# A change to a kernel

A Trainium2 kernel in Tile for eight cores. Each change is traced through the code before it is run; then its result is given, and at the end why.

## The inputs

From the reference program:

~~~python
kernel_name = 'mk_adj_resnorm_d2_adj_256_572df4'
def setup_float32(seed: int = 0):
    np.random.seed(seed)
    _w = jnp.asarray
    def _rec_inputs():
        import jax
        import jax.numpy as jnp
        _gk = jax.random.key(0)
        x = -0.0002928 + 1 * jax.random.normal(jax.random.fold_in(_gk, 1), (16, 1024, 256), jnp.float32)
        _a = jax.random.bernoulli(jax.random.fold_in(_gk, 2), 0.015625, (1024, 1024))
        _a = jnp.logical_or(_a, jnp.swapaxes(_a, -1, -2))
        _a = jnp.logical_or(_a, jnp.eye(1024, dtype=bool))
        _af = _a.astype(jnp.float32)
        _af = _af * jax.random.uniform(jax.random.fold_in(_gk, 3), (1024, 1024), jnp.float32, 0.05, 5.06092)
        adj = _af
        return x, adj
    x, adj = _rec_inputs()
    def _L0_gnn_setup():
        import jax, jax.numpy as jnp
        import numpy as np
        HEADS = 4
        key = jax.random.key(0)
        k1, k2, k3 = jax.random.split(key, 3)
        B, N, C = (16, 1024, 256)
        x = jax.random.normal(k1, (B, N, C), dtype=jnp.float32)
        para = jnp.ones((1, C, 32, 32), dtype=jnp.float32)
        adj = jax.random.normal(k2, (N, N), dtype=jnp.float32)
        kv_w = jax.random.normal(k3, (C, 2 * C), dtype=jnp.float32) * 0.02
        return {'x': x, 'para': para, 'adj': adj, 'kv_w': kv_w}
    _L0_gnn_all = _L0_gnn_setup()
    _L0_gnn_in = {k: v for k, v in _L0_gnn_all.items() if k in ('para', 'kv_w', )}
    del _L0_gnn_all
    def _L1_gnn_setup():
        import jax, jax.numpy as jnp
        import numpy as np
        N = 6890
        B = 32
        IN_DIM = 256
        HID_DIM = 128
        def _make_adj(key):
            a = jax.random.uniform(key, (N, N), dtype=jnp.float32)
            a = (a < 0.001).astype(jnp.float32)
            a = jnp.maximum(a, a.T)
            deg = jnp.sum(a, axis=1, keepdims=True)
            return a / jnp.maximum(deg, 1.0)
        def _graph_conv(x, adj, w_loop, w_neigh, b):
            loop = jnp.einsum('bnd,dh->bnh', x, w_loop)
            neigh = jnp.einsum('nm,bmh->bnh', adj, jnp.einsum('bnd,dh->bnh', x, w_neigh))
            return loop + neigh + b
        key = jax.random.key(0)
        k = jax.random.split(key, 8)
        s1 = 1.0 / np.sqrt(IN_DIM)
        s2 = 1.0 / np.sqrt(HID_DIM)
        return {'x': jax.random.normal(k[0], (B, N, IN_DIM), dtype=jnp.float32), 'adj': _make_adj(k[1]), 'w1_loop': jax.random.normal(k[2], (IN_DIM, HID_DIM), dtype=jnp.float32) * s1, 'w1_neigh': jax.random.normal(k[3], (IN_DIM, HID_DIM), dtype=jnp.float32) * s1, 'b1': jnp.zeros((HID_DIM,), dtype=jnp.float32), 'w2_loop': jax.random.normal(k[4], (HID_DIM, IN_DIM), dtype=jnp.float32) * s2, 'w2_neigh': jax.random.normal(k[5], (HID_DIM, IN_DIM), dtype=jnp.float32) * s2, 'b2': jnp.zeros((IN_DIM,), dtype=jnp.float32)}
    _L1_gnn_all = _L1_gnn_setup()
    _L1_gnn_in = {k: v for k, v in _L1_gnn_all.items() if k in ('w1_loop', 'w1_neigh', 'b1', 'w2_loop', 'w2_neigh', 'b2', )}
    del _L1_gnn_all
    return {
        "x": x,
        "adj": adj,
        "L0_gnn_para": _L0_gnn_in["para"],
        "L0_gnn_kv_w": _L0_gnn_in["kv_w"],
        "L1_gnn_w1_loop": _L1_gnn_in["w1_loop"],
        "L1_gnn_w1_neigh": _L1_gnn_in["w1_neigh"],
        "L1_gnn_b1": _L1_gnn_in["b1"],
        "L1_gnn_w2_loop": _L1_gnn_in["w2_loop"],
        "L1_gnn_w2_neigh": _L1_gnn_in["w2_neigh"],
        "L1_gnn_b2": _L1_gnn_in["b2"],
    }
def setup_inputs():
    return {k: jnp.asarray(v).astype(jnp.bfloat16) for k, v in setup_float32(0).items()}
~~~

## The kernel

This version passes the check below.

~~~python
import concourse.bass as bass
import concourse.tile as tile
from concourse import mybir
from concourse.libnrt import (
    PhysicalAddress,
    get_dma_mask_from_physical,
    logical_to_physical_core_id,
)
from concourse.masks import make_identity
_N_CORES = 8
F32 = mybir.dt.float32
BF16 = mybir.dt.bfloat16
F16 = mybir.dt.float16
ACT = mybir.ActivationFunctionType
ALU = mybir.AluOpType
NB = 2
N = 1024
C = 256
REC_LO = 1e-30
REC_HI = 1e26
def input_shard_spec():
    return {"x": (("core_a", "core_b", "hbm"), None, None)}
class Background:
    def __init__(self):
        self.gens = []
        self.ready = {}
        self.t = 0.0
        self.hold = None
    def push(self, gen):
        self.gens.append(gen)
        self.ready[id(gen)] = self.t
    def _advance(self, gen):
        try:
            kind, ns = next(gen)
        except StopIteration:
            self.gens.remove(gen)
            self.hold = None
            return
        if kind != "gap":
            self.t += ns
        self.hold = gen if kind == "hold" else None
        self.ready[id(gen)] = self.t + (ns if kind == "gap" else 0)
    def fill(self, until):
        while self.t < until:
            gen = self.hold or next((g for g in self.gens if self.ready[id(g)] <= self.t), None)
            if gen is None:
                return
            self._advance(gen)
    def finish(self, gen):
        while gen in self.gens:
            ready = [g for g in self.gens if self.ready[id(g)] <= self.t]
            if self.hold:
                self._advance(self.hold)
            elif gen in ready:
                self._advance(gen)
            elif ready:
                self._advance(ready[0])
            else:
                self.t = min(self.ready[id(g)] for g in self.gens)
    def flush(self):
        while self.gens:
            self.finish(self.gens[0])
def kernel(tc: tile.TileContext, ins: dict, outs: list) -> None:
    nc = tc.nc
    x, adj = ins["x"], ins["adj"]
    out = outs[0]
    kscale = (1.0 + 1e-06) / (8.0 + 1e-06)
    from contextlib import ExitStack
    with ExitStack() as ctx:
        const = ctx.enter_context(tc.sbuf_pool(name="const", bufs=1))
        keep = ctx.enter_context(tc.sbuf_pool(name="keep", bufs=1))
        psum = ctx.enter_context(tc.psum_pool(name="psum", bufs=3))
        ctx.enter_context(tc.manual_schedule(engines={mybir.EngineType.PE}))
        bg = Background()
        pid = nc.sync.partition_id()
        nc.scalar.preload_act_table(ACT.Exp)
        xT = [keep.tile([128, 2, N], BF16, name=f"xT{b}") for b in range(NB)]
        x_nat = [keep.tile([128, 8, C], BF16, name=f"xn{b}") for b in range(NB)]
        adj_n = keep.tile([128, 8, N], BF16, name="adj_n")
        adjT = keep.tile([128, 8, N], BF16, name="adjT")
        para = const.tile([128, 2, N], BF16, name="para")
        kvw = const.tile([128, 2, 2 * C], BF16, name="kvw")
        w1n = const.tile([128, 2, 128], BF16, name="w1n")
        w1l = const.tile([128, 2, 128], BF16, name="w1l")
        w2n = const.tile([128, C], BF16, name="w2n")
        w2l = const.tile([128, C], BF16, name="w2l")
        b1b = const.tile([128, 1], BF16, name="b1b")
        b1 = const.tile([128, 1], F32, name="b1")
        b2p = const.tile([128, C], BF16, name="b2p")
        ones = const.tile([128, 128], BF16, name="ones")
        ident = const.tile([128, 128], BF16, name="ident")
        mhalf = const.tile([128, 8], F32, name="mhalf")
        adj_v = adj[:, :].rearrange("(t p) m -> p t m", p=128)
        nc.sync.dma_start_transpose(out=xT[0][:], in_=x[0])
        nc.sync.dma_start(out=kvw[:], in_=ins["L0_gnn_kv_w"][:, :].rearrange("(k p) m -> p k m", p=128))
        for t in range(0, 8, 4):
            nc.sync.dma_start(out=adj_n[:, t:t + 4, 0:512], in_=adj_v[:, t:t + 4, 0:512])
        nc.sync.dma_start(out=x_nat[0][:], in_=x[0].rearrange("(t p) c -> p t c", p=128))
        pv_ = ins["L0_gnn_para"][:, :, :, :].rearrange("a (k p) h w -> p (a k) (h w)", p=128)
        nc.sync.dma_start(out=para[:], in_=pv_)
        nc.sync.dma_start(out=adj_n[:, :, 512:1024], in_=adj_v[:, :, 512:1024])
        nc.sync.dma_start_transpose(out=xT[1][:], in_=x[1])
        nc.sync.dma_start(out=x_nat[1][:], in_=x[1].rearrange("(t p) c -> p t c", p=128))
        nc.vector.memset(ones[:], 1.0)
        nc.gpsimd.memset(mhalf[:], -0.5)
        make_identity(nc, ident[:])
        nc.sync.dma_start(out=w1n[:], in_=ins["L1_gnn_w1_neigh"][:, :].rearrange("(k p) m -> p k m", p=128))
        nc.sync.dma_start(out=w1l[:], in_=ins["L1_gnn_w1_loop"][:, :].rearrange("(k p) m -> p k m", p=128))
        nc.sync.dma_start(out=w2n[:], in_=ins["L1_gnn_w2_neigh"][:, :])
        nc.sync.dma_start(out=w2l[:], in_=ins["L1_gnn_w2_loop"][:, :])
        nc.sync.dma_start(out=b1b[:], in_=ins["L1_gnn_b1"][:].unsqueeze(1))
        nc.gpsimd.memset(b2p[:], 0.0)
        nc.sync.dma_start(out=b2p[0:1, :], in_=ins["L1_gnn_b2"][:].unsqueeze(0))
        nc.gpsimd.tensor_copy(out=b1[:], in_=b1b[:])
        nc.sync.dma_start_transpose(out=adjT[:], in_=adj[:, :])
        c_bc = [keep.tile([128, 512 if b == 0 else N], F32, name=f"cbc{b}") for b in range(NB)]
        nbias = [keep.tile([128, 8], F32, name=f"nb{b}") for b in range(NB)]
        kT = [keep.tile([128, 2, N], BF16, name=f"kT{b}") for b in range(NB)]
        qT = [keep.tile([128, 2, N], BF16, name=f"qT{b}") for b in range(NB)]
        vA = [keep.tile([128, 8, 4, 65], BF16, name=f"vA{b}") for b in range(NB)]
        recs = [keep.tile([128, 8, 4], F32, name=f"recs{b}") for b in range(NB)]
        for b in range(NB):
            nc.gpsimd.memset(vA[b][:, :, :, 64:65], 1.0)
        ph = ctx.enter_context(tc.sbuf_pool(name="ph", bufs=2))
        wgp = ctx.enter_context(tc.sbuf_pool(name="wgp", bufs=9))
        pp = ctx.enter_context(tc.sbuf_pool(name="pp", bufs=17))
        l1 = ctx.enter_context(tc.sbuf_pool(name="l1", bufs=1))
        stage = nc.dram_tensor("stage", [8, NB, N * C], BF16)
        def wtile(shape, dt=F32):
            return psum.tile(shape, dt, tag="w", name="w", bufs=2)
        def stile(shape):
            return psum.tile(shape, F32, tag="s", name="s")
        def evac(eng, out, in_):
            if eng == "a":
                nc.scalar.activation(out=out, in_=in_, func=ACT.Copy)
            else:
                nc.vector.tensor_copy(out=out, in_=in_)
        cps = {}
        def nb_part(b):
            w2 = wtile([128, 8])
            for t in range(8):
                for k in range(2):
                    nc.tensor.matmul(w2[:, t:t + 1], lhsT=xT[b][:, k, t * 128:(t + 1) * 128], rhs=ones[:, 0:1],
                                     start=(k == 0), stop=(k == 1))
            nc.vector.tensor_scalar(out=nbias[b][:], in0=w2[:], scalar1=-1.0 / 512.0, scalar2=None, op0=ALU.mult)
        def c_part(b, h, w):
            for k in range(2):
                nc.tensor.matmul(w, lhsT=ones[:], rhs=xT[b][:, k, h * 512:(h + 1) * 512], start=(k == 0), stop=(k == 1))
        def cstats(b):
            nb_part(b)
            yield "pe", 500
            for h in range(2):
                w = wtile([128, 512])
                c_part(b, h, w[:])
                nc.vector.tensor_copy(out=c_bc[b][:, h * 512:(h + 1) * 512], in_=w[:])
                yield "pe", 525
        def k_part(b, kc, h, w):
            for k in range(2):
                nc.tensor.matmul(w, lhsT=kvw[:, k, kc * 128:(kc + 1) * 128], rhs=xT[b][:, k, h * 512:(h + 1) * 512],
                                 start=(k == 0), stop=(k == 1))
        def v_part(b, t, w):
            for k in range(2):
                nc.tensor.matmul(w, lhsT=xT[b][:, k, t * 128:(t + 1) * 128], rhs=kvw[:, k, C:2 * C],
                                 start=(k == 0), stop=(k == 1))
        def v_evac(b, t0, t1_, w, eng):
            evac(eng, vA[b][:, t0:t1_, :, 0:64], w.rearrange("p t (h d) -> p t h d", h=4))
        def kproj(b):
            for kc in range(2):
                for h in range(2):
                    w = wtile([128, 512])
                    k_part(b, kc, h, w[:])
                    evac("v", kT[b][:, kc, h * 512:(h + 1) * 512], w[:])
                    yield "pe", 525
        def vproj(b):
            for g in range(4):
                w = wtile([128, 2, C])
                for j in range(2):
                    v_part(b, g * 2 + j, w[:, j, :])
                v_evac(b, g * 2, g * 2 + 2, w[:], "v")
                yield "pe", 525
        wg = {}
        def wg_unit(b, h, u, sub_eng):
            th = ph.tile([128, 2, 512], F16, name="th", bufs=3)
            if h is None:
                nc.scalar.activation(out=th[:].rearrange("p a m -> p (a m)"), in_=c_bc[b][:], func=ACT.Tanh,
                                     bias=nbias[b][:, u:u + 1], scale=1.0 / 512.0)
                aj = adj_n[:, u, :].rearrange("p (a m) -> p a m", a=2)
            else:
                src = cps[b][:, 0:512] if h == 0 else c_bc[b][:]
                for j in range(2):
                    nc.scalar.activation(out=th[:, j, :], in_=src, func=ACT.Tanh,
                                         bias=nbias[b][:, 2 * u + j:2 * u + j + 1], scale=1.0 / 512.0)
                aj = adj_n[:, 2 * u:2 * u + 2, h * 512:(h + 1) * 512]
            thi = th[:].bitcast(mybir.dt.uint16)
            nc.vector.tensor_scalar(out=thi, in0=thi, scalar1=0x7FFF, scalar2=None, op0=ALU.bitwise_and)
            if sub_eng == "p":
                nc.gpsimd.tensor_scalar(out=th[:], in0=th[:], scalar1=1.0, scalar2=-1.0, op0=ALU.mult, op1=ALU.add)
            else:
                nc.vector.tensor_scalar(out=th[:], in0=th[:], scalar1=1.0, scalar2=None, op0=ALU.subtract)
            g = wgp.tile([128, 2, 512], BF16, name="wgt")
            nc.vector.tensor_tensor(out=g[:], in0=th[:], in1=aj, op=ALU.mult)
            for j in range(2):
                if h is None:
                    wg[b, j, u] = g[:, j, :]
                else:
                    wg[b, h, 2 * u + j] = g[:, j, :]
        def wg_units(b, h, sub_eng):
            for u in range(8 if h is None else 4):
                wg_unit(b, h, u, sub_eng)
                act(1100)
                yield "gap", 1500
        def g_evac(b, h, ct, w):
            tmp = ph.tile([128, 512], BF16, name="gtmp", bufs=1)
            nc.vector.tensor_tensor(out=tmp[:], in0=w, in1=para[:, ct, h * 512:(h + 1) * 512], op=ALU.mult)
            nc.vector.tensor_scalar(out=qT[b][:, ct, h * 512:(h + 1) * 512], in0=tmp[:], scalar1=-1.0, scalar2=0.0,
                                    op0=ALU.mult, op1=ALU.max)
        def gpart(b, h):
            for ct in range(2):
                w = wtile([128, 512])
                for t in range(8):
                    nc.tensor.matmul(w[:], lhsT=x_nat[b][:, t, ct * 128:(ct + 1) * 128], rhs=wg[b, h, t],
                                     start=(t == 0), stop=(t == 7))
                    if t % 2:
                        yield "hold", 525
                g_evac(b, h, ct, w[:])
            for t in range(8):
                wg.pop((b, h, t))
            flags.add(("g", b, h))
        def chain(*gens):
            for g in gens:
                yield from g
        flags = set()
        def after(f0, f1, gen):
            while f0 not in flags or f1 not in flags:
                yield "gap", 300
            yield from gen
        pre = {}
        Pt = {}
        sched = {"act": 0.0, "done": []}
        def act(ns):
            sched["act"] = max(sched["act"], bg.t) + ns
        def step(b, h, pr, mt):
            s = stile([128, 2, 512])
            for i in range(2):
                nc.tensor.matmul(s[:, i, :], lhsT=kT[b][i * 64:(i + 1) * 64, pr, mt * 128:(mt + 1) * 128],
                                 rhs=qT[b][i * 64:(i + 1) * 64, pr, h * 512:(h + 1) * 512], start=True, stop=True)
            p = pp.tile([128, 2, 512], BF16, name="p")
            nc.scalar.activation(out=p[:], in_=s[:], func=ACT.Exp, scale=float(kscale))
            Pt[b, h, pr, mt] = p
            if len(sched["done"]) >= 3:
                bg.t = max(bg.t, sched["done"][-3])
            bg.t += 263 if mt % 2 == 0 else 480
            sched["act"] = max(sched["act"], bg.t + 150) + 904
            sched["done"].append(sched["act"])
        def pre_tile(b, h):
            if (b, h) not in pre:
                pre[b, h] = l1.tile([128, 4, C], BF16, name="pre", bufs=2)
            return pre[b, h]
        def pv_norm(b, h, pr, i, w, j0, j1):
            rec = recs[b][:, (h * 2 + pr) * 2 + i, j0:j1]
            nc.vector.reciprocal(out=rec, in_=w[:, j0:j1, 64])
            c0 = pr * 128 + i * 64
            nc.vector.tensor_tensor(out=pre_tile(b, h)[:, j0:j1, c0:c0 + 64], in0=w[:, j0:j1, 0:64],
                                    in1=rec.unsqueeze(2).to_broadcast([128, j1 - j0, 64]), op=ALU.mult)
        def pv(b, h, pr):
            yield "gap", 1300
            ps = [Pt.pop((b, h, pr, mt)) for mt in range(8)]
            for i in range(2):
                w = wtile([128, 4, 65])
                for j in range(4):
                    for mt in range(8):
                        nc.tensor.matmul(w[:, j, :], lhsT=ps[mt][:, i, j * 128:(j + 1) * 128],
                                         rhs=vA[b][:, mt, pr * 2 + i, :], start=(mt == 0), stop=(mt == 7))
                    yield "hold", 290
                pv_norm(b, h, pr, i, w, 0, 4)
            flags.add(("pv", b, h, pr))
        def ln_stats(src, j0, j1, eps, mv, rs):
            n = j1 - j0
            st = l1.tile([128, 4, 6], F32, name="st", bufs=4)
            ve = l1.tile([128, 4], F32, name="ve", bufs=4)
            for j in range(n):
                nc.vector.bn_stats(out=st[:, j, :], in_=src[:, j, :])
            for j in range(n):
                nc.vector.bn_aggr(out=mv[:, j0 + j, :], in_=st[:, j, :])
            nc.vector.tensor_scalar(out=ve[:, 0:n], in0=mv[:, j0:j1, 1], scalar1=float(eps), scalar2=None, op0=ALU.add)
            nc.gpsimd.tensor_tensor(out=rs[:, j0:j1], in0=ve[:, 0:n], in1=mhalf[:, 0:n], op=ALU.pow)
        y3 = {}
        t1 = {}
        yT = {}
        hT = {}
        uT = {}
        def l1_tiles(b):
            if b not in yT:
                yT[b] = l1.tile([128, 2, N], BF16, name="yT", bufs=2)
                t1[b] = l1.tile([128, 8, 128], BF16, name="t1", bufs=2)
                hT[b] = l1.tile([128, N], BF16, name="h1T", bufs=2)
                uT[b] = l1.tile([128, N], BF16, name="uT", bufs=2)
                for h in range(2):
                    y3[b, h] = l1.tile([128, 4, C], BF16, name="y3", bufs=4)
        def front_stats(b, h, tail):
            p = pre_tile(b, h)
            mv = l1.tile([128, 4, 2], F32, name="mva", bufs=4)
            rs = l1.tile([128, 4], F32, name="rsa", bufs=4)
            add_eng = nc.vector if tail else nc.gpsimd
            step_ = 2 if tail else 4
            for j0 in range(0, 4, step_):
                j1 = j0 + step_
                add_eng.tensor_tensor(out=p[:, j0:j1, :], in0=p[:, j0:j1, :], in1=x_nat[b][:, h * 4 + j0:h * 4 + j1, :],
                                      op=ALU.add)
                ln_stats(p[:, j0:j1, :], j0, j1, 1e-5, mv, rs)
            return p, mv, rs
        def l1_front(b, h, tail=False):
            l1_tiles(b)
            step_ = 2 if tail else 4
            yield "gap", 1000
            cb = guard_count(b, h)
            p, mv, rs = front_stats(b, h, tail)
            yield "gap", 1500
            ci = guard_flag(cb)
            yield "gap", 5000
            fallback(b, h, ci, p, mv, rs)
            ys = {}
            for j0 in range(0, 4, step_):
                y = l1.tile([128, step_, C], BF16, name="y%d" % step_, bufs=2 if tail else 1)
                for j in range(step_):
                    nc.vector.tensor_scalar(out=y[:, j, :], in0=p[:, j0 + j, :], scalar1=mv[:, j0 + j, 0:1],
                                            scalar2=rs[:, j0 + j:j0 + j + 1], op0=ALU.subtract, op1=ALU.mult)
                ys[j0] = y
            yield "gap", 2000
            for j0 in range(0, 4, step_):
                j1 = j0 + step_
                y = ys[j0]
                w = wtile([128, 2, step_ * 128], BF16)
                for ct in range(2):
                    for j in range(step_):
                        nc.tensor.transpose(w[:, ct, j * 128:(j + 1) * 128], y[:, j, ct * 128:(ct + 1) * 128], ident[:])
                n0 = (h * 4 + j0) * 128
                evac("a" if tail else "v", yT[b][:, :, n0:n0 + step_ * 128], w[:])
                nc.gpsimd.tensor_scalar(out=y3[b, h][:, j0:j1, :], in0=y[:], scalar1=3.0, scalar2=0.0, op0=ALU.mult, op1=ALU.add)
                yield "pe", 150 * step_
            yield "gap", 1500
            for j0 in range(0, 4, step_):
                j1 = j0 + step_
                w = wtile([128, step_, 128])
                for j in range(step_):
                    t = h * 4 + j0 + j
                    for k in range(2):
                        nc.tensor.matmul(w[:, j, :], lhsT=yT[b][:, k, t * 128:(t + 1) * 128], rhs=w1n[:, k, :],
                                         start=(k == 0), stop=(k == 1))
                evac("v", t1[b][:, h * 4 + j0:h * 4 + j1, :], w[:])
                yield "pe", 150 * step_
            flags.add(("front", b, h))
            yield "gap", 1300
        def h1_a(b, h, w):
            for mt in range(4):
                nc.tensor.matmul(w, lhsT=t1[b][:, mt, :], rhs=adjT[:, mt, h * 512:(h + 1) * 512],
                                 start=(mt == 0), stop=False)
                yield "hold", 263
            if h == 0:
                for k in range(2):
                    nc.tensor.matmul(w, lhsT=w1l[:, k, :], rhs=yT[b][:, k, 0:512], start=False, stop=False)
                yield "hold", 525
        def h1_b(b, h, w):
            if h == 1:
                for k in range(2):
                    nc.tensor.matmul(w, lhsT=w1l[:, k, :], rhs=yT[b][:, k, 512:1024], start=False, stop=False)
                yield "hold", 525
            for mt in range(4, 8):
                nc.tensor.matmul(w, lhsT=t1[b][:, mt, :], rhs=adjT[:, mt, h * 512:(h + 1) * 512],
                                 start=False, stop=(mt == 7))
                yield "hold", 263
        def h1_relu(b, h, w, eng):
            sl = slice(h * 512, (h + 1) * 512)
            if eng == "a":
                nc.scalar.activation(out=hT[b][:, sl], in_=w, func=ACT.Relu, bias=b1[:, 0:1])
            else:
                nc.vector.tensor_scalar(out=hT[b][:, sl], in0=w, scalar1=b1[:, 0:1], scalar2=0.0, op0=ALU.add, op1=ALU.max)
        hn = {}
        def h1_tr(b, h, eng):
            if b not in hn:
                hn[b] = l1.tile([128, 8, 128], BF16, name="h1n", bufs=2)
            wt = wtile([128, 4, 128], BF16)
            for j in range(4):
                t = h * 4 + j
                nc.tensor.transpose(wt[:, j, :], hT[b][:, t * 128:(t + 1) * 128], ident[:])
            evac(eng, hn[b][:, h * 4:(h + 1) * 4, :], wt[:])
            yield "pe", 280
        def u_part(b, h, eng):
            w = wtile([128, 512])
            for mt in range(8):
                nc.tensor.matmul(w[:], lhsT=hn[b][:, mt, :], rhs=adjT[:, mt, h * 512:(h + 1) * 512],
                                 start=(mt == 0), stop=(mt == 7))
                yield "hold", 263
            evac(eng, uT[b][:, h * 512:(h + 1) * 512], w[:])
        def l1_mid(b):
            for h in range(2):
                w = wtile([128, 512])
                yield from h1_a(b, h, w[:])
                yield from h1_b(b, h, w[:])
                h1_relu(b, h, w[:], "v")
            yield "gap", 1300
            for h in range(2):
                yield from h1_tr(b, h, "v")
            yield "gap", 1300
            for h in range(2):
                yield from u_part(b, h, "v")
        zt = {}
        def z_pre(b, t, w):
            nc.tensor.matmul(w, lhsT=ones[:], rhs=b2p[:].unsqueeze(1).to_broadcast([128, 2, C]), start=True, stop=False)
            for j in range(2):
                nc.tensor.matmul(w[:, j, :], lhsT=hT[b][:, (t + j) * 128:(t + j + 1) * 128], rhs=w2l[:], start=False, stop=False)
        def l1_back(b, t, w, tail=False):
            for j in range(2):
                nc.tensor.matmul(w[:, j, :], lhsT=uT[b][:, (t + j) * 128:(t + j + 1) * 128], rhs=w2n[:], start=False,
                                 stop=(j == 1))
            r = l1.tile([128, 2, C], F32, name="r", bufs=3)
            nc.vector.scalar_tensor_tensor(out=r[:], in0=w, scalar=0.0, in1=y3[b, t // 4][:, t % 4:t % 4 + 2, :],
                                           op0=ALU.max, op1=ALU.add)
            mv = l1.tile([128, 2, 2], F32, name="mvb", bufs=4)
            rs = l1.tile([128, 2], F32, name="rsb", bufs=4)
            ln_stats(r[:], 0, 2, 4e-5, mv, rs)
            o = l1.tile([128, 2, C], BF16, name="o", bufs=4)
            if tail:
                nm = l1.tile([128, 2], F32, name="nm", bufs=4)
                nc.vector.scalar_tensor_tensor(out=nm[:], in0=mv[:, :, 0], scalar=-1.0, in1=rs[:], op0=ALU.mult, op1=ALU.mult)
            for j in range(2):
                if tail:
                    nc.scalar.activation(out=o[:, j, :], in_=r[:, j, :], func=ACT.Identity, scale=rs[:, j:j + 1],
                                         bias=nm[:, j:j + 1])
                else:
                    nc.vector.tensor_scalar(out=o[:, j, :], in0=r[:, j, :], scalar1=mv[:, j, 0:1], scalar2=rs[:, j:j + 1],
                                            op0=ALU.subtract, op1=ALU.mult)
            send(b, t, 2, o)
        def guard_count(b, h):
            ok = l1.tile([128, 16], BF16, name="ok", bufs=2)
            ok2 = l1.tile([128, 16], BF16, name="ok2", bufs=2)
            cnt = l1.tile([128, 1], F32, name="cnt", bufs=2)
            cb = l1.tile([128, 1], BF16, name="cb", bufs=2)
            rv = recs[b][:, h * 4:(h + 1) * 4, :].rearrange("p a c -> p (a c)")
            nc.vector.tensor_scalar(out=ok[:], in0=rv, scalar1=REC_LO, scalar2=None, op0=ALU.is_ge)
            nc.vector.scalar_tensor_tensor(out=ok2[:], in0=rv, scalar=REC_HI, in1=ok[:], op0=ALU.is_le, op1=ALU.mult)
            nc.vector.tensor_reduce(out=cnt[:], in_=ok2[:], op=ALU.add, axis=mybir.AxisListType.X)
            nc.vector.tensor_copy(out=cb[:], in_=cnt[:])
            return cb
        def guard_flag(cb):
            ci = l1.tile([128, 1], mybir.dt.int32, name="ci", bufs=2)
            w = wtile([128, 1])
            nc.tensor.matmul(w[:], lhsT=ones[:], rhs=cb[:], start=True, stop=True)
            nc.vector.tensor_copy(out=ci[:], in_=w[:])
            return ci
        def fallback(b, h, ci, p, mv, rs):
            ET = mybir.EngineType
            val = nc.values_load(ci[0:1, 0:1], engines=[ET.PE, ET.Activation, ET.DVE, ET.Pool, ET.SP])
            q_ = qT[b][:].rearrange("p a n -> p (a n)")
            k_ = kT[b][:].rearrange("p a n -> p (a n)")
            v_ = vA[b][:].rearrange("p t a d -> p t (a d)")
            p_ = p[:].rearrange("p t c -> p (t c)")
            with tc.If(val < 128 * 16):
                with tc.For_i(0, 8) as it:
                    j, pr = it // 2, it % 2
                    fq = l1.tile([128, 128], BF16, name="fq", bufs=1)
                    fk = l1.tile([128, N], BF16, name="fk", bufs=1)
                    fv = l1.tile([128, 8, 130], BF16, name="fv", bufs=1)
                    nc.vector.tensor_copy(out=fq[:], in_=q_[:, bass.ds(pr * N + j * 128 + h * 512, 128)])
                    nc.vector.tensor_copy(out=fk[:], in_=k_[:, bass.ds(pr * N, N)])
                    nc.vector.tensor_copy(out=fv[:], in_=v_[:, :, bass.ds(pr * 130, 130)])
                    for i in range(2):
                        s = stile([128, N])
                        for hh in range(2):
                            nc.tensor.matmul(s[:, hh * 512:(hh + 1) * 512],
                                             lhsT=fq[i * 64:(i + 1) * 64, :],
                                             rhs=fk[i * 64:(i + 1) * 64, hh * 512:(hh + 1) * 512],
                                             start=True, stop=True)
                        mx = l1.tile([128, 1], F32, name="fmx", bufs=1)
                        nc.vector.tensor_reduce(out=mx[:], in_=s[:], op=ALU.max, axis=mybir.AxisListType.X)
                        nc.vector.tensor_scalar(out=mx[:], in0=mx[:], scalar1=-float(kscale), scalar2=None, op0=ALU.mult)
                        scr = l1.tile([128, 2 * N], BF16, name="scr", bufs=1)
                        fe, ft = scr[:, 0:N], scr[:, N:2 * N].rearrange("p (t c) -> p t c", t=8)
                        den = l1.tile([128, 1], F32, name="fden", bufs=1)
                        nc.scalar.activation(out=fe, in_=s[:], func=ACT.Exp, scale=float(kscale), bias=mx[:, 0:1],
                                             accum_out=den[:])
                        nc.vector.reciprocal(out=den[:], in_=den[:])
                        wt = wtile([128, 8, 128], BF16)
                        for mt in range(8):
                            nc.tensor.transpose(wt[:, mt, :], fe[:, mt * 128:(mt + 1) * 128], ident[:])
                        nc.vector.tensor_copy(out=ft, in_=wt[:])
                        wo = wtile([128, 64])
                        for mt in range(8):
                            nc.tensor.matmul(wo[:], lhsT=ft[:, mt, :], rhs=fv[:, mt, i * 65:i * 65 + 64],
                                             start=(mt == 0), stop=(mt == 7))
                        nc.vector.tensor_scalar(out=p_[:, bass.ds(j * C + pr * 128 + i * 64, 64)], in0=wo[:],
                                                scalar1=den[:, 0:1], scalar2=None, op0=ALU.mult)
                nc.vector.tensor_tensor(out=p[:], in0=p[:], in1=x_nat[b][:, h * 4:(h + 1) * 4, :], op=ALU.add)
                ln_stats(p[:], 0, 4, 1e-5, mv, rs)
        def l1_rest(b):
            yield from l1_mid(b)
            for t in range(0, 8, 2):
                w = wtile([128, 2, C])
                z_pre(b, t, w[:])
                yield "hold", 525
                l1_back(b, t, w[:])
                yield "pe", 263
        cc = ctx.enter_context(tc.collective(replica_groups=[list(range(8))], shared_outs=[stage[:]], sems=8))
        state = {"entered": False, "n": 0}
        def send(b, t0, nt, o):
            sem = cc.sems[state["n"]]
            state["n"] += 1
            lo, hi = t0 * 128, (t0 + nt) * 128
            sv = stage[:, b, lo * C:hi * C]
            ov = out[:, :, :].rearrange("(r b) n c -> b r n c", b=2)[b]
            nc.sync.dma_start(out=ov[0, lo:hi].rearrange("(t p) c -> p t c", p=128), in_=o[:])
            for arm in tc.SwitchCoreId([mybir.EngineType.Pool], n=256):
                par = arm.node_id_4 & 1
                rank = arm.logical % 8
                base = arm.logical % 128 - rank
                root = logical_to_physical_core_id(base, par, trn_type="TRN2")
                if rank == 0:
                    if not state["entered"]:
                        cc.wait_entry_barrier(synchronizes=[stage[:]])
                    total = 0
                    for r in range(1, 8):
                        ps = logical_to_physical_core_id(base + r, par, trn_type="TRN2")
                        total += get_dma_mask_from_physical(ps, root).bit_count()
                    cc.wait_inc(sem, total, acquire=[sv])
                else:
                    pa = PhysicalAddress.from_phys(root, node_id=arm.node_id_4)
                    cc.remote_dma(sv[rank].rearrange("(t p c) -> p t c", p=128, c=C), o[:], remote_sem=sem,
                                  pid=pa.pnc, routing_id=pa.rid,
                                  dma_engine_mask=get_dma_mask_from_physical(arm.pa.phys, root))
            state["entered"] = True
            with tc.If(pid == 0):
                nc.sync.dma_start(out=ov[1:8, lo:hi].rearrange("r (p f) c -> p r (f c)", p=128),
                                  in_=sv[1:8].rearrange("r (p f) -> p r f", p=128))
        def drain(g):
            for _ in g:
                pass
        junk = const.tile([128, 512], BF16, name="junk")
        nc.vector.memset(junk[:], 1.0)
        wm = stile([128, N])
        def warm(n):
            for _ in range(n):
                nc.tensor.matmul(wm[:, 0:256], lhsT=junk[:, 0:128], rhs=junk[:, 0:256], start=True, stop=True)
        warm(15)
        wc = stile([128, N])
        cps[0] = wc
        c_part(0, 0, wc[:, 0:512])
        nb_part(0)
        c_part(0, 1, wc[:, 512:1024])
        warm(4)
        nc.vector.tensor_copy(out=c_bc[0][:], in_=wc[:, 512:1024])
        wk = [None, None]
        for kc in range(2):
            wk[kc] = stile([128, N])
            for h in range(2):
                k_part(0, kc, h, wk[kc][:, h * 512:(h + 1) * 512])
        for u in range(4):
            wg_unit(0, 0, u, "v")
        for kc in range(2):
            evac("a", kT[0][:, kc, :], wk[kc][:])
        wgs = [wtile([128, 512]) for _ in range(2)]
        wv = [None, None]
        for u in range(4):
            for t in (2 * u, 2 * u + 1):
                for ct in range(2):
                    nc.tensor.matmul(wgs[ct][:], lhsT=x_nat[0][:, t, ct * 128:(ct + 1) * 128], rhs=wg[0, 0, t],
                                     start=(t == 0), stop=(t == 7))
            if u == 3:
                break
            if u >= 1:
                wv[u - 1] = stile([128, 4, C])
                for j in range(4):
                    v_part(0, (u - 1) * 4 + j, wv[u - 1][:, j, :])
        for ct in range(2):
            g_evac(0, 0, ct, wgs[ct][:])
        for g in range(2):
            v_evac(0, g * 4, g * 4 + 4, wv[g][:], "a")
        gA = chain(wg_units(0, 1, "v"), gpart(0, 1))
        gB = chain(cstats(1), wg_units(1, None, "p"), gpart(1, 0))
        gB2 = chain(kproj(1), vproj(1))
        gC = after(("g", 1, 0), ("g", 1, 0), gpart(1, 1))
        bg.push(gA)
        bg.push(gB)
        bg.push(gB2)
        need = {(0, 1, 0): [gA], (1, 0, 0): [gB, gB2], (1, 1, 0): [gC]}
        order = [(b, h, pr) for b in range(NB) for h in range(2) for pr in range(2)]
        last = order[-1]
        for (b, h, pr) in order:
            for g in need.get((b, h, pr), []):
                bg.finish(g)
            for mt in range(8):
                step(b, h, pr, mt)
                if mt % 2:
                    bg.fill(max(sched["done"][-2], bg.t + 1500))
            if (b, h, pr) != last:
                bg.push(pv(b, h, pr))
            if pr == 1 and (b, h) != (1, 1):
                bg.push(after(("pv", b, h, 0), ("pv", b, h, 1), l1_front(b, h)))
            if (b, h, pr) == (0, 1, 1):
                bg.push(gC)
                bg.push(after(("front", 0, 0), ("front", 0, 1), l1_rest(0)))
        bg.flush()
        b, h, pr = last
        ps = [Pt.pop((b, h, pr, mt)) for mt in range(8)]
        wl = [wtile([128, 4, 65]) for _ in range(2)]
        for mt in range(8):
            for i in range(2):
                for j in range(4):
                    nc.tensor.matmul(wl[i][:, j, :], lhsT=ps[mt][:, i, j * 128:(j + 1) * 128],
                                     rhs=vA[b][:, mt, pr * 2 + i, :], start=(mt == 0 and j == 0), stop=(mt == 7 and j == 3))
        for j0 in (0, 2):
            for i in range(2):
                pv_norm(b, h, pr, i, wl[i], j0, j0 + 2)
        wh = stile([128, N])
        for h in range(2):
            drain(h1_a(1, h, wh[:, h * 512:(h + 1) * 512]))
        drain(l1_front(1, 1, tail=True))
        for h in range(2):
            drain(h1_b(1, h, wh[:, h * 512:(h + 1) * 512]))
            h1_relu(1, h, wh[:, h * 512:(h + 1) * 512], "va"[h])
        drain(h1_tr(1, 0, "v"))
        drain(h1_tr(1, 1, "a"))
        drain(u_part(1, 0, "a"))
        drain(u_part(1, 1, "a"))
        zs = [stile([128, 4, C]) for _ in range(2)]
        for t in range(0, 8, 2):
            z_pre(1, t, zs[t // 4][:, t % 4:t % 4 + 2, :])
        for t in range(0, 8, 2):
            l1_back(1, t, zs[t // 4][:, t % 4:t % 4 + 2, :], tail=True)
~~~

## The check

Each version is built for the chip and then run in the instruction-level simulator with its race detector on. The run must end, and the outputs must be finite and agree with the reference within bounds. A version can fail by a data race, a semaphore race, a deadlock, NaN or inf, wrong values, a read of memory that it has not written, or a refusal by the build. The simulator fills memory that was never written with NaN and refuses most reads of bytes that still belong to an earlier tile. Tile gives a tile its slot at its first write; tiles of one tag take their slots in the order in which the code first writes them, while other ready work may be reordered; a deadlock over slots is found when the kernel is built. The race detector takes semaphore waits and drains, with what follows from them, as order. Queue order serves between TensorE's matmuls and transposes, except in the row-tile case below; on another engine it does not order a compute instruction's write after an earlier compute instruction's read, whatever the distance. It also counts as data races, when nothing orders them, two engines on one PSUM bank and 32-partition quadrant, reads included; two matmuls from different row tiles of one tiling mode into one bank and quadrant; and two Pool instructions in which different Q7 cores both read or both write the same 16 partitions, the cores being counted from each operand's start partition. A wait on an engine's compute instruction covers its earlier compute instructions. Most reads of SBUF or PSUM bytes last written under another tensor's name are refused, padding included.

## Change 1, to the kernel above

~~~diff
--- before.py
+++ after.py
@@ -26,8 +26,8 @@
         self.ready = {}
         self.t = 0.0
         self.hold = None
-    def push(self, gen):
-        self.gens.append(gen)
+    def push(self, gen, first=False):
+        self.gens.insert(0 if first else len(self.gens), gen)
         self.ready[id(gen)] = self.t
     def _advance(self, gen):
         try:
@@ -59,7 +59,11 @@
                 self.t = min(self.ready[id(g)] for g in self.gens)
     def flush(self):
         while self.gens:
-            self.finish(self.gens[0])
+            gen = self.hold or next((g for g in self.gens if self.ready[id(g)] <= self.t), None)
+            if gen is None:
+                self.t = min(self.ready[id(g)] for g in self.gens)
+            else:
+                self._advance(gen)
 def kernel(tc: tile.TileContext, ins: dict, outs: list) -> None:
     nc = tc.nc
     x, adj = ins["x"], ins["adj"]
@@ -301,11 +305,10 @@
             p = pre_tile(b, h)
             mv = l1.tile([128, 4, 2], F32, name="mva", bufs=4)
             rs = l1.tile([128, 4], F32, name="rsa", bufs=4)
-            add_eng = nc.vector if tail else nc.gpsimd
             step_ = 2 if tail else 4
             for j0 in range(0, 4, step_):
                 j1 = j0 + step_
-                add_eng.tensor_tensor(out=p[:, j0:j1, :], in0=p[:, j0:j1, :], in1=x_nat[b][:, h * 4 + j0:h * 4 + j1, :],
+                nc.vector.tensor_tensor(out=p[:, j0:j1, :], in0=p[:, j0:j1, :], in1=x_nat[b][:, h * 4 + j0:h * 4 + j1, :],
                                       op=ALU.add)
                 ln_stats(p[:, j0:j1, :], j0, j1, 1e-5, mv, rs)
             return p, mv, rs
@@ -315,9 +318,9 @@
             yield "gap", 1000
             cb = guard_count(b, h)
             p, mv, rs = front_stats(b, h, tail)
-            yield "gap", 1500
+            yield "gap", 1000
             ci = guard_flag(cb)
-            yield "gap", 5000
+            yield "gap", 2500
             fallback(b, h, ci, p, mv, rs)
             ys = {}
             for j0 in range(0, 4, step_):
@@ -326,7 +329,7 @@
                     nc.vector.tensor_scalar(out=y[:, j, :], in0=p[:, j0 + j, :], scalar1=mv[:, j0 + j, 0:1],
                                             scalar2=rs[:, j0 + j:j0 + j + 1], op0=ALU.subtract, op1=ALU.mult)
                 ys[j0] = y
-            yield "gap", 2000
+            yield "gap", 1400
             for j0 in range(0, 4, step_):
                 j1 = j0 + step_
                 y = ys[j0]
@@ -338,7 +341,7 @@
                 evac("a" if tail else "v", yT[b][:, :, n0:n0 + step_ * 128], w[:])
                 nc.gpsimd.tensor_scalar(out=y3[b, h][:, j0:j1, :], in0=y[:], scalar1=3.0, scalar2=0.0, op0=ALU.mult, op1=ALU.add)
                 yield "pe", 150 * step_
-            yield "gap", 1500
+            yield "gap", 1000
             for j0 in range(0, 4, step_):
                 j1 = j0 + step_
                 w = wtile([128, step_, 128])
@@ -350,7 +353,7 @@
                 evac("v", t1[b][:, h * 4 + j0:h * 4 + j1, :], w[:])
                 yield "pe", 150 * step_
             flags.add(("front", b, h))
-            yield "gap", 1300
+            yield "gap", 1000
         def h1_a(b, h, w):
             for mt in range(4):
                 nc.tensor.matmul(w, lhsT=t1[b][:, mt, :], rhs=adjT[:, mt, h * 512:(h + 1) * 512],
@@ -581,6 +584,7 @@
         bg.push(gA)
         bg.push(gB)
         bg.push(gB2)
+        bg.push(gC)
         need = {(0, 1, 0): [gA], (1, 0, 0): [gB, gB2], (1, 1, 0): [gC]}
         order = [(b, h, pr) for b in range(NB) for h in range(2) for pr in range(2)]
         last = order[-1]
@@ -592,37 +596,52 @@
                 if mt % 2:
                     bg.fill(max(sched["done"][-2], bg.t + 1500))
             if (b, h, pr) != last:
-                bg.push(pv(b, h, pr))
+                bg.push(pv(b, h, pr), first=True)
             if pr == 1 and (b, h) != (1, 1):
-                bg.push(after(("pv", b, h, 0), ("pv", b, h, 1), l1_front(b, h)))
+                bg.push(after(("pv", b, h, 0), ("pv", b, h, 1), l1_front(b, h)), first=True)
             if (b, h, pr) == (0, 1, 1):
-                bg.push(gC)
                 bg.push(after(("front", 0, 0), ("front", 0, 1), l1_rest(0)))
+        def last_pv():
+            b, h, pr = last
+            yield "gap", 700
+            ps = [Pt.pop((b, h, pr, mt)) for mt in range(8)]
+            wl = stile([128, 2, 512])
+            wl = [wl[:, i, 0:260].rearrange("p (t d) -> p t d", d=65) for i in range(2)]
+            for mt in range(8):
+                for i in range(2):
+                    for j in range(4):
+                        nc.tensor.matmul(wl[i][:, j, :], lhsT=ps[mt][:, i, j * 128:(j + 1) * 128],
+                                         rhs=vA[b][:, mt, pr * 2 + i, :], start=(mt == 0 and j == 0),
+                                         stop=(mt == 7 and j == 3))
+                yield "pe", 290
+            for j0 in (0, 2):
+                for i in range(2):
+                    pv_norm(b, h, pr, i, wl[i], j0, j0 + 2)
+            flags.add(("pv", b, h, pr))
+        def tail():
+            wh = stile([128, N])
+            for h in range(2):
+                yield from h1_a(1, h, wh[:, h * 512:(h + 1) * 512])
+            while ("front", 1, 1) not in flags:
+                yield "gap", 200
+            yield "gap", 600
+            for h in range(2):
+                yield from h1_b(1, h, wh[:, h * 512:(h + 1) * 512])
+                h1_relu(1, h, wh[:, h * 512:(h + 1) * 512], "va"[h])
+            yield "gap", 400
+            for h in range(2):
+                yield from h1_tr(1, h, "va"[h])
+            yield "gap", 600
+            zs = [stile([128, 4, C]) for _ in range(2)]
+            for h in range(2):
+                yield from u_part(1, h, "a")
+                for t in range(h * 4, h * 4 + 4, 2):
+                    z_pre(1, t, zs[t // 4][:, t % 4:t % 4 + 2, :])
+                yield "pe", 1050
+            for t in range(0, 8, 2):
+                l1_back(1, t, zs[t // 4][:, t % 4:t % 4 + 2, :], tail=True)
+                yield "pe", 263
+        bg.push(after(("front", 1, 0), ("front", 1, 0), tail()), first=True)
+        bg.push(after(("pv", 1, 1, 0), ("pv", 1, 1, 1), l1_front(1, 1, tail=True)), first=True)
+        bg.push(last_pv(), first=True)
         bg.flush()
-        b, h, pr = last
-        ps = [Pt.pop((b, h, pr, mt)) for mt in range(8)]
-        wl = [wtile([128, 4, 65]) for _ in range(2)]
-        for mt in range(8):
-            for i in range(2):
-                for j in range(4):
-                    nc.tensor.matmul(wl[i][:, j, :], lhsT=ps[mt][:, i, j * 128:(j + 1) * 128],
-                                     rhs=vA[b][:, mt, pr * 2 + i, :], start=(mt == 0 and j == 0), stop=(mt == 7 and j == 3))
-        for j0 in (0, 2):
-            for i in range(2):
-                pv_norm(b, h, pr, i, wl[i], j0, j0 + 2)
-        wh = stile([128, N])
-        for h in range(2):
-            drain(h1_a(1, h, wh[:, h * 512:(h + 1) * 512]))
-        drain(l1_front(1, 1, tail=True))
-        for h in range(2):
-            drain(h1_b(1, h, wh[:, h * 512:(h + 1) * 512]))
-            h1_relu(1, h, wh[:, h * 512:(h + 1) * 512], "va"[h])
-        drain(h1_tr(1, 0, "v"))
-        drain(h1_tr(1, 1, "a"))
-        drain(u_part(1, 0, "a"))
-        drain(u_part(1, 1, "a"))
-        zs = [stile([128, 4, C]) for _ in range(2)]
-        for t in range(0, 8, 2):
-            z_pre(1, t, zs[t // 4][:, t % 4:t % 4 + 2, :])
-        for t in range(0, 8, 2):
-            l1_back(1, t, zs[t // 4][:, t % 4:t % 4 + 2, :], tail=True)
~~~

### Trace

1. Hunks in order.
 - `push` gains `first`.
 - `flush` becomes a time-driven loop instead of repeated `finish`.
 - The `front_stats` add always runs on VectorE.
 - Five gaps in `l1_front` shrink.
 - `gC` is pushed at the start instead of after group (0,1,1).
 - `pv` and `l1_front` are pushed at the head of the list.
 - The straight-line tail becomes `last_pv()`, `l1_front(1,1,tail=True)` and `tail()`. The last `wl` moves from two "w" tiles to one "s" tile, and `zs` is now filled half by half.

2. PSUM total. Tag "w" has 2 slots of one bank. Tag "s" has 3 slots of two banks, for [128,2,512] or [128,N] F32 (4 KiB). That makes 2 + 6 = 8 banks. The new `stile([128, 2, 512])` fits the existing tag, so the total is unchanged. No SBUF tag grows.

3. `flush` and holds. Could a generator holding an open "w" tile be interrupted, so that two tiles stay open and a third is requested? `gen = self.hold or next(...)` always resumes the holder. `pv`, `gpart`, `u_part` and the z loop of `l1_rest` yield "hold" while their `w` is open. `guard_flag`, `h1_tr` and both transpose and w1n loops evacuate before they yield. At most one "w" tile is therefore open across a yield. When nothing is ready, `self.t = min(...)` makes one generator ready, so the Python loop ends once the flags come.

4. Flags. `last_pv` sets ("pv",1,1,1). `pv(1,1,0)` was pushed before group (1,1,1). The two release `l1_front(1,1)`, which sets ("front",1,1). `tail` starts on ("front",1,0) and polls for ("front",1,1). The waits run one way, from `pv(1,1,0)` and `last_pv`, which wait on no flag, through `l1_front(1,1)` to `tail`, so there is no cycle.

5. `gC` early. Its gate is ("g",1,0), set at the end of `gpart(1,0)`. It reads `wg[1,1,t]`, stored by `wg_unit(1,None,u)` as `g[:, 1, :]` for u = 0..7. `gpart(1,0)` pops only the (1,0,t) keys, so all eight remain. It runs sooner than before, which frees the `wgt` slots sooner. `bg.finish(gC)` on a finished generator falls through at `while gen in self.gens`.

6. `wgt` has 9 slots and 16 tiles: 0–3 for (0,0), 4–7 for (0,1), 8–15 for b=1. Tile 13 needs tile 4, which is read by `gpart(0,1)`. `gA` stands ahead of `gB` and is finished before (0,1,0). Can `gpart(1,0)` on PE come ahead of `gpart(0,1)`? `gA` needs four 1500 gaps, `gB` needs `cstats` plus eight, and `gA` is chosen first when both are ready. The order holds.

7. Tag "p" has 17 slots. Step tile 17 (group 2, mt=1) reuses tile 0, which needs `pv(0,0,0)` on PE before the score matmul that waits on that exp, three "s" slots later. That `pv` is pushed at the end of group 0 with gap 1300 and about 2320 of holds. It now sits at the head, so it runs inside group 1. A middle case: tile 33 reuses tile 16, read by `pv(0,1,0)`, which runs in group 3. `finish(gB)` before group 4 may delay `pv(0,1,1)`, but its tile 24 is wanted only by tile 41 in group 5. The head position shortens these distances.

8. Tag "pre" has 2 slots. `pv_norm` of (1,0,0) writes `pre[1,0]` into the slot of `pre[0,0]`, whose last reader is the `y` loop of `l1_front(0,0)`. If that `pv` preceded `guard_flag(0,0)` on PE, its "w" tiles would block the guard's "w" tile. `l1_front(0,0)` is pushed after group 1 and `pv(1,0,0)` after group 4, roughly three groups of about 7 µs. The front needs 1000 + 1000 + 2500 of gap before `y` and is now near the head. `pre[1,1]` against `pre[0,1]` has the same distance.

9. Tag "y4" has 1 slot, and later fronts outrank earlier ones. Could front (0,1) write `y` before front (0,0) has issued its transposes? Front (0,1) waits for `pv(0,1,1)`, two groups after front (0,0) was pushed, and front (0,0) needs about 1400 after `y`. Only short `pv` bursts outrank it in between. Front (1,0) follows front (0,1) by two groups as well.

10. Start of the new tail. At first `last_pv` yields gap 700 and front (1,1) is gated. If ("front",1,0) is set, `h1_a(1,...)` runs first. It writes `wh` in the slot of an early step tile, released by its exp. Its reads are `t1[1]` mt 0–3 and `yT[1]` columns 0:512, all written by front (1,0). The following `yield "gap", 200` clears the hold, and `last_pv` proceeds with `wl` in another "s" slot.

11. `wl`. View i is `wl[:, i, 0:260]`, 1040 bytes inside bank i, rearranged to [128,4,65]. For mt=0, j=0 `start` clears the bank's bits; j=1..3 find clear bits and overwrite; mt=1..7 add. The Trainium skill's PSUM page gives this as the first idiom for groups sharing a bank, with disjoint columns. The yields between mt trips let in matmuls of other tiles only, hence other banks. `pv_norm` reads columns 0:64 and 64 of each block, all written.

12. "s" slots with the fallback. `wh` stays open across `fallback(1,1)`, whose two `s` tiles need slots. `wl` ends at `pv_norm`, before ("pv",1,1,1), so two slots remain. Should `fallback(1,0)` land among the `last_pv` trips, `wh` does not exist yet, because its gate is front (1,0). Later `zs[0]` and `zs[1]` need two slots beside `wh`; three exist, and `wh` is released by `h1_relu`.

13. `h1_b(1,h)` follows ("front",1,1), so `t1` mt 4–7 and `yT` 512:1024 exist. Bank h of `wh` continues its group with `start=False`, and nothing else has written that bank. `h1_tr` writes both halves of `hn[1]` before `u_part`, which reads mt 0–7.

14. `zs`: `u_part(1,0)` evacuates `uT` 0:512, then `z_pre` t=0,2 opens the two banks of `zs[0]`; h=1 does the same with `zs[1]`. `l1_back` t=0 closes with `stop=(j == 1)`. Each [128,2,256] view is exactly one bank. The reads of `hT` for t=4..7 follow both relus.

15. VectorE add: `p` and `x_nat` are both bf16 in SBUF from partition 0, so quadrants agree. The Pool ops left there read SBUF only.

16. Sends. `l1_rest(0)` may now interleave with `tail`, but `state["n"]` counts emission order, identical on every core, with 4 + 4 = 8 sends for 8 sems. Each uses its own `sv` region and semaphore. Rank 0's Pool waits need only the other ranks' sends, which never wait on rank 0 after entry. Tags `r` (3) and `o` (4) have no holder that spans a yield.

17. Weighing. The riskiest new access is `wh`, open across `last_pv` and the fallback in the three-slot "s" tag. It is closed by `wl` ending before `flags.add(("pv", b, h, pr))`, which gates front (1,1). Next is the estimated timing behind "pre" and "y4" in steps 8 and 9, where the margin is wide. No fault was found, so the forecast is a pass, with slot deadlock as the remaining danger.

Verdict before the run: it passes the check (chance of passing: 82 in 100).

### Result

The version passed the check.

## Why change 1 passed

A near version deadlocked:

~~~text
concourse.bass_interp.DeadlockException: Deadlock detected!
Tile pre_1088 (needed by I-1089, InstTensorTensor from kernel.py::267) is waiting for a slot of tag 'pre' (without tag= or offset=, a tile's tag is its name) of pool 'l1' (bufs=2); all of that tag's slots are held by pre_551, pre_858.
Tile w_1136 (needed by I-1137, InstMatmult from kernel.py::451) is waiting for a slot of tag 'w' (without tag= or offset=, a tile's tag is its name) of pool 'psum' (bufs=2); all of that tag's slots are held by w_1054, w_1090.
If the tiles on a line above must be live at the same time, raise bufs= for their tag or give some of them another tag.
[cut]
~~~

From that version to this one:

~~~diff
--- before.py
+++ after.py
@@ -599,5 +599,5 @@
                 bg.push(pv(b, h, pr), first=True)
             if pr == 1 and (b, h) != (1, 1):
-                bg.push(after(("pv", b, h, 0), ("pv", b, h, 1), l1_front(b, h)))
+                bg.push(after(("pv", b, h, 0), ("pv", b, h, 1), l1_front(b, h)), first=True)
             if (b, h, pr) == (0, 1, 1):
                 bg.push(after(("front", 0, 0), ("front", 0, 1), l1_rest(0)))
~~~

The weakest place is tag `pre`, two slots. `pre[1,0]` is first written in `pv_norm` of `pv(1,0,0)` and takes the slot of `pre[0,0]`, whose readers end in `l1_front(0,0)`. That front must first pass `guard_flag`, a TensorE matmul into tag `w`. TensorE follows emission order (`manual_schedule(engines={mybir.EngineType.PE})`), so the front's matmuls must be emitted before `pv(1,0,0)` fills both `w` slots.

The line that secures this pushes `after(..., l1_front(b, h))` with `first=True`. `fill` takes the first ready generator, so the front then precedes the pending `gB`, `gB2` and `gC`.

The near version appended it behind them, while each `pv` went to the head. Its message fits: `pre_1088` waits, likely `pre[1,0]`, with `pre_551` and `pre_858` likely `pre[0,0]` and `pre[0,1]`. `w_1054` and `w_1090` are likely the two accumulators of that `pv`, which cannot be evacuated without the `pre` tile. `w_1136` is needed by the matmul at line 451, which, counted from the hunk headers, is the one in `guard_flag`. It belongs to a front, likely the delayed `l1_front(0,0)`, so the readers that would free `pre_551` are never reached.

The deciding rule comes from the code's emission order with Tile's slots; the message shows the circle. The build stops there, so nothing reaches a chip.

The trace in hindsight. The forecast was right. Step 8 decided it: it names the slot pair and the `guard_flag` block, and mentions the front being "near the head", but rests on rough group times. Step 9 is false in "Only short `pv` bursts outrank it in between": `finish` takes its own generator first (`elif gen in ready`), so `gA`, then `gB` and `gB2`, can precede the front. Step 16 is false in "Rank 0's Pool waits" as far as it means the send counts: `cc.wait_inc` as called here only announces the count and holds no engine, and rank 0's later access to that `sv` region waits for it. Step 17 ranks `wh` as the riskiest access and calls the `pre` margin "wide" on a guess; the near version deadlocks on `pre` with one argument removed. The pass settles the slot doubts of steps 8, 9 and 12 for the build.

To carry over. When background generators are re-prioritised under a manual TensorE order, check for each small-`bufs` tag that the generator releasing the old tile is emitted before the one that first writes the new tile, above all when both also need the same PSUM tag.
